# A change to a kernel

A Trainium2 kernel in raw Bass. Each change is traced through the code before it is run; then its result is given, and at the end why.

## The inputs

From the reference program:

~~~python
kernel_name = 'mk_hybrid_d1_jaxref_r4_432eb4'
~~~

The reference program's inputs, by name, type and shape:

~~~text
L0_attn_a_x: float32 [16, 512, 256]
L0_attn_a_ln1_w: float32 [256]
L0_attn_a_ln1_b: float32 [256]
L0_attn_a_ln2_w: float32 [256]
L0_attn_a_ln2_b: float32 [256]
L0_attn_a_time_decay: float32 [256]
L0_attn_a_time_first: float32 [256]
L0_attn_a_time_mix_k: float32 [1, 1, 256]
L0_attn_a_time_mix_v: float32 [1, 1, 256]
L0_attn_a_time_mix_r: float32 [1, 1, 256]
L0_attn_a_w_key: float32 [256, 256]
L0_attn_a_w_value: float32 [256, 256]
L0_attn_a_w_recept: float32 [256, 256]
L0_attn_a_w_output: float32 [256, 256]
L0_attn_a_f_time_mix_k: float32 [1, 1, 256]
L0_attn_a_f_time_mix_r: float32 [1, 1, 256]
L0_attn_a_f_w_key: float32 [256, 1024]
L0_attn_a_f_w_recept: float32 [256, 256]
L0_attn_a_f_w_value: float32 [1024, 256]
L0_attn_b_conv_w: float32 [256, 1, 4]
L0_attn_b_conv_b: float32 [256]
L0_attn_b_W_r: float32 [256, 256]
L0_attn_b_b_r: float32 [256]
L0_attn_b_W_i: float32 [256, 256]
L0_attn_b_b_i: float32 [256]
L0_attn_b_log_a: float32 [256]
L0_attn_b_W_out: float32 [256, 256]
L0_attn_b_gamma: float32 [256]
L0_ffn_scores: float32 [1024, 8]
L0_ffn_expert_weights: float32 [1024, 2]
L0_ffn_expert_indices: int32 [1024, 2]
L0_ffn_w1: float32 [8, 256, 1024]
L0_ffn_w2: float32 [8, 1024, 256]
L0_ffn_bias: float32 [256]
~~~

## The kernel

This version passes the check below. Parts that the changes do not touch are left out, as marked.

~~~python
import concourse.bass as bass
from concourse import mybir
from contextlib import ExitStack
F32 = mybir.dt.float32
F32R = mybir.dt.float32r
I32 = mybir.dt.int32
ALU = mybir.AluOpType
ACT = mybir.ActivationFunctionType
B, T, D = 16, 512, 256
P = 128
DC = D // P
TC = T // P
FF = 1024
FC = FF // P
E, TOPK = 8, 2
NB = 2
NTOK = NB * T
NASG = NTOK * TOPK
NCH = NTOK // P
NT = NASG // P + E - 1
# ... lines 21 to 24 left out
SPECIAL = 3
# ... lines 26 to 33 left out
        self.sem, self.names, self.runs = sem, names, runs
    def count(self, run, name):
        return run * len(self.names) + self.names.index(name) + 1
def await_step(eng, steps, run, name):
    if isinstance(run, int):
        if run < 0:
            return
        run = min(run, steps.runs - 1)
    eng.wait_ge(steps.sem, steps.count(run, name))
def numbered(name, n):
    return [f"{name}{k}" for k in range(n)]
def hybrid_kernel(nc, x, vecs, bias_row, gamma_row, w_key, w_value, w_recept, w_output, f_w_key, f_w_recept,
                  f_w_value, w_r_t, w_i_t, w_out_t, expert_weights, expert_indices, w1, w2, out):
    ctx = ExitStack()
    with ctx:
        def sb(name, shape, dt=F32):
            return ctx.enter_context(nc.sbuf_tensor(name, shape, dt))
        def sem(name):
            return ctx.enter_context(nc.semaphore(name))
        def steps(name, names, runs):
            return Steps(sem(name), names, runs)
        ident = sb("ident", [P, P])
# ... lines 56 to 77 left out
        x2_space = sb("x2_space", [P, 2, TC, D])
# ... lines 79 to 119 left out
        hid = sb("hid", [P, FC, T])
        sf = sb("sf", [P, TC, D])
        place_of_a = DC * (T + 3) + 3 * DC * T
# ... lines 123 to 126 left out
        space = sb("space", [P, place_of_a + 4 * DC * T])
# ... lines 128 to 135 left out
        fo = aa.rearrange("p a (b n) -> p (a b) n", n=D)
        fwk_whole = space[:, 0:DC * FF].rearrange("p (c n) -> p c n", c=DC)
        gw_whole = space[:, DC * FF:DC * FF + 2 * DC * D].rearrange("p (g c n) -> p g c n", g=2, c=DC)
        SET = DC * FF + FC * D
        expert_sets = [s_[:, 0:2 * SET].rearrange("p (s n) -> p s n", s=2) for s_ in (space, mix_space)]
        picked = space[:, place_of_a:place_of_a + NCH * TOPK * D].rearrange("p (c k n) -> p c k n", c=NCH, k=TOPK)
# ... lines 142 to 144 left out
        xf = sb("xf", [P, NCH, D])
        choice_w = sb("choice_w", [P, NCH, TOPK])
        slot_i = sb("slot_i", [P, NCH * TOPK], I32)
        token_id = sb("token_id", [P, NCH], I32)
        token_of_slot = sb("token_of_slot", [P, NT], I32)
        token_idx = sb("token_idx", [P, 1], I32)
        table = sb("table", [1, NT + E], I32)
        xs = sb("xs", [P, D])
        xst = sb("xst", [P, DC, P])
        ys = sb("ys", [P, D])
        square = ys
        lent = [x2_space[:].rearrange("p w a n -> p w (a n)"), dec[:].rearrange("p w a n -> p w (a n)")]
        tile_rows = [s_[:, 1] for s_ in lent]
        tile_cols = [s_[:, 0].rearrange("p (j n) -> p j n", n=P) for s_ in lent]
        xfn = [s_.rearrange("p w (c n) -> p (w c) n", n=D) for s_ in lent]
        psum = ctx.enter_context(nc.psum_tensor("psum", [P, 8, T], F32))
        bank_t = psum[:, 0:DC, :]
        ring = [psum[:, 2 + n, :] for n in range(4)]
        ring_rows = psum[:, 4:6, :]
# ... lines 164 to 171 stand in the diff
            note_at[0] += n
            return ys[0:E, note_at[0] - n:note_at[0]]
        ones_e, tile_no, past = note(NT), note(NT), note(NT)
        before = note(E)
        upto = note(E)
        expert_id, ntiles, ends, starts = note(1), note(1), note(1), note(1)
        ntiles_i = note(2).bitcast(I32)
        token_table = nc.dram_tensor("token_table", (NT * P, 1), I32, kind="Internal").ap()
        xf_rows = nc.dram_tensor("xf_rows", (NTOK, D), F32, kind="Internal").ap()
        ys_rows = nc.dram_tensor("ys_rows", (NT * P, D), F32, kind="Internal").ap()
# ... lines 182 to 205 left out
        ev1 = steps("ev1", numbered("e", DC), B)
        ev2 = steps("ev2", numbered("e", DC), B)
        ev3 = steps("ev3", numbered("x", DC) + numbered("c", DC), B)
        mix1 = steps("mix1", ["d"] + numbered("k", DC) + numbered("v", DC) + numbered("r", DC), B)
        mix2 = steps("mix2", ["d"] + numbered("k", DC) + ["hi", "lo"] + numbered("r", DC), B)
# ... lines 211 to 227 left out
        gates_out = steps("gates_out", numbered("r", DC) + numbered("i", DC) + numbered("a", DC) + ["ln", "sc"], B)
        rec = steps("rec", ["na", "om", "b", "h0", "h1"], B)
        rproj = steps("rproj", ["a", "o"], B)
        sumsq = steps("sumsq", numbered("s", TC), B)
        fin = steps("fin", ["ms"] + numbered("f", TC), B)
        fin_pow = steps("fin_pow", ["p"], B)
        res = steps("res", ["o"], B)
        gin = steps("gin", ["in"], B)
        route = steps("route", ["idx", "one", "rank", "n", "nf", "ni", "start", "end", "tab0", "pos", "past", "tab1",
                                "slot"], 1)
        route_pe = steps("route_pe", ["ends", "slots", "experts"], 1)
        idx_loaded = sem("idx_loaded")
        table_zeroed = sem("table_zeroed")
        table_written = sem("table_written")
# ... lines 242 to 246 left out
        expert_loaded = [sem(f"expert_loaded{n}") for n in range(2)]
        expert_ready = sem("expert_ready")
        gathered = sem("gathered")
        idx_copied = sem("idx_copied")
        xs_t = sem("xs_t")
        xst_ready = sem("xst_ready")
        up_done = sem("up_done")
        gelu_done = sem("gelu_done")
        hid_t = sem("hid_t")
        hidt_ready = sem("hidt_ready")
        tiles_done = sem("tiles_done")
        y_out = sem("y_out")
        y_stored = sem("y_stored")
# ... lines 260 to 275 left out
        def at(i, n):
            return isinstance(i, int) and i == n
        def rows_of(b):
            return xf[:, TC * b:TC * (b + 1), :] if isinstance(b, int) and b < NB else x2
# ... lines 280 to 283 left out
        def _(sp):
            def load_x(b):
                await_step(sp, ln1, b - 1, "st3")
                await_step(sp, keep_y, b - 1, "xb")
                src = x[b] if isinstance(b, int) else x[bass.DynSlice(b, 1)].rearrange("a t d -> (a t) d")
                sp.dma_start(x_in[:], src.rearrange("(c p) d -> p c d", p=P)).then_inc(x_loaded, 16)
            sp.dma_start(vec[:], vecs).then_inc(consts_loaded, 16)
            load_x(0)
            sp.dma_start(asg_i[:], expert_indices.rearrange("n k -> (n k)").partition_broadcast(E)).then_inc(idx_loaded, 16)
            for dst, src in ((wk[:], w_key), (wv[:], w_value), (wr[:], w_recept), (wo[:], w_output), (fwk_whole, f_w_key),
                             (fwr[:], f_w_recept), (fwv[:], f_w_value), (gw_whole[:, 0], w_r_t), (gw_whole[:, 1], w_i_t),
                             (gwo[:], w_out_t)):
                sp.dma_start(dst, src.rearrange("(c p) n -> p c n", p=P)).then_inc(weights_loaded, 16)
            sp.dma_start(bias[:], bias_row.partition_broadcast(P)).then_inc(weights_loaded, 16)
            sp.dma_start(gamma[:], gamma_row.partition_broadcast(P)).then_inc(weights_loaded, 16)
            sp.dma_start(choice_w[:], expert_weights.rearrange("(c p) k -> p c k", p=P)).then_inc(weights_loaded, 16)
            sp.wait_ge(consts_made, 8)
            sp.dma_start(token_table.rearrange("(p t) a -> p (t a)", p=P),
                         xs[:, 0:NT].bitcast(I32)).then_inc(table_zeroed, 16)
# ... lines 303 to 322 stand in the diff
                if at(i, SPECIAL):
                    normalised_out(0)
                    await_step(sp, fk, SPECIAL - 1, f"f{FC - 1}")
# ... lines 326 to 329 left out
                if has(i, -2, NB, B - 1):
                    await_step(sp, res, i - 2, "o")
                    dst = out[i - 2] if isinstance(i, int) else out[bass.DynSlice(i - 2, 1)].rearrange("a t d -> (a t) d")
                    sp.dma_start(dst.rearrange("(c p) d -> p c d", p=P), fo[:]).then_inc(out_stored, 16)
            def normalised_out(f):
                if f == 0:
                    sp.wait_ge(table_written, 16 * NCH * TOPK)
                    sp.dma_start(token_of_slot[:], token_table.rearrange("(t p) a -> p (t a)", p=P),
                                 allow_slow_non_contiguous=True).then_inc(table_loaded, 16)
# ... lines 339 to 347 stand in the diff
                    sp.wait_ge(tiles_done, last + (1 + f * NT))
                    load_expert(f, e)
                    announce_expert(f, e)
            turns(sp, turn)
            experts(1)
            for b in range(NB):
                await_step(sp, merged, 1, f"q{TC * (b + 1) - 1}")
                sp.dma_start(out[b].rearrange("(c p) d -> p c d", p=P), xf[:, TC * b:TC * (b + 1), :])\
                    .then_inc(out_stored, 16)
            sp.wait_ge(out_stored, 16 * B)
        @block.gpsimd
        def _(pool):
            pool.memset(ident[:], 0.0).then_inc(consts_made, 1)
            pool.memset(xs[:], 0.0).then_inc(consts_made, 1)
            pool.memset(half_neg[:], -0.5).then_inc(consts_made, 1)
            pool.memset(ones_e, 1.0).then_inc(consts_made, 1)
            pool.memset(before, 1.0).then_inc(consts_made, 1)
            pool.memset(upto, 1.0).then_inc(consts_made, 1)
            pool.iota(token_id[:], pattern=[[P, NCH]], base=0, channel_multiplier=1).then_inc(consts_made, 1)
            pool.wait_ge(consts_made, 7)
            pool.affine_select(out=ident[:], in_=ident[:], compare_op=ALU.not_equal, fill=1.0, base=0,
                               pattern=[[-1, P]], channel_multiplier=1).then_inc(consts_made, 1)
            pool.affine_select(out=before, in_=before, compare_op=ALU.is_gt, fill=0.0, base=0,
                               pattern=[[1, E]], channel_multiplier=-1).then_inc(consts_made, 1)
            pool.affine_select(out=upto, in_=upto, compare_op=ALU.is_ge, fill=0.0, base=0,
                               pattern=[[1, E]], channel_multiplier=-1).then_inc(consts_made, 1)
            pool.iota(expert_id, pattern=[[0, 1]], base=0, channel_multiplier=1,
# ... lines 375 to 381 left out
            pool.sem_inc(tiles_done, 1)
            pool.sem_inc(y_out, 1)
            pool.sem_inc(y_stored, 16)
            def power(dst, src, done):
                pool.tensor_tensor(dst, src, half_neg[:, 0:src.shape[1]], ALU.pow).then_inc(done, 1)
# ... lines 387 to 421 left out
            def norm3(b):
# ... lines 423 to 426 left out
                await_step(pool, tr_in, SPECIAL + 1 if isinstance(b, int) and b < NB else b + 2, "t")
                await_apart(pool, hat3.sem, hat3.count(b, "pow"))
                scale_rows(xhat[2], rows_of(b), 2, 0, hat3, b, "h")
            def keep3(b):
# ... lines 431 to 435 left out
                await_step(pool, res, b - 1, "o")
# ... lines 437 to 440 left out
            def gated_input(b):
                await_step(pool, gates_out, b, "i1")
                pool.tensor_tensor(ig[:], ig[:], cv[:], ALU.mult).then_inc(gin.sem, 1)
            def residual(b):
                await_step(pool, fin, b, f"f{TC - 1}")
                pool.tensor_tensor(rows_of(b) if isinstance(b, int) and b < NB else fo, fo, x2b, ALU.add).then_inc(res.sem, 1)
# ... lines 447 to 453 left out
            def squares(b):
                for j in range(FC):
                    await_step(pool, relu, b, f"f{j}")
                    pool.tensor_tensor(hid[:, j, :], hid[:, j, :], hid[:, j, :], ALU.mult).then_inc(sq.sem, 1)
            def turn(i):
# ... lines 459 to 462 left out
                if at(i, SPECIAL):
                    first_gather(0)
# ... lines 465 to 471 stand in the diff
                if at(i, SPECIAL + 1):
                    keep3(1)
# ... lines 474 to 478 left out
                if at(i, SPECIAL + 1):
                    mean_power(1)
# ... lines 481 to 490 stand in the diff
                if at(i, SPECIAL):
                    norm3(0)
# ... lines 493 to 508 left out
                    norm_power(0)
                if has(i, 1, 0, B - 1) and not at(i, SPECIAL):
# ... lines 511 to 525 stand in the diff
            def gather(t, n):
                src = token_of_slot[:, bass.DynSlice(t, 1)]
                pool.tensor_copy(token_idx[:], src).then_inc(idx_copied, 1)
                await_apart(pool, idx_copied, n + 1)
                pool.indirect_dma_start(out=xs[:], out_offset=None, in_=xf_rows,
                                        in_offset=bass.IndirectOffsetOnAxis(ap=token_idx[:, 0:1], axis=0)).then_inc(gathered, 16)
            def first_gather(f):
                if f == 0:
                    pool.wait_ge(table_loaded, 16)
                else:
# ... lines 536 to 545 stand in the diff
                    for k in range(TOPK):
                        n = c * TOPK + k
                        pool.indirect_dma_start(
# ... lines 549 to 556 stand in the diff
        def _(act):
            act.wait_ge(consts_loaded, 16)
# ... lines 559 to 565 left out
            def norm_out(dst, w, b, ev):
                for c in range(DC):
                    nc.scalar.activation(dst[:, c, 1:T + 1], bank_t[:, c, :], ACT.Identity, bias=col(b, c),
                                         scale=col(w, c)).then_inc(ev.sem, 1)
            def keys(b):
                await_step(act, wkv, b - 1, "out")
                for n, (name, dst) in enumerate((("k", kc), ("v", vc), ("r", sr))):
                    for c in range(DC):
                        await_step(act, kvr, b, f"{name}{c}")
                        nc.scalar.activation(dst[:, c, :], ring[(2 * n + c) % 4], ACT.Sigmoid if name == "r" else ACT.Copy)\
                            .then_inc(kvr_out.sem, 1)
            def conv_in(b):
                await_step(act, tr_rec, b, "t")
                await_step(act, gin, b - 1, "in")
                await_step(act, gates, b - 1, "i1")
                if at(b, 0):
                    act.wait_ge(cols_made, 6)
                for c in range(DC):
                    nc.scalar.activation(xc[:, c, 3:T + 3], bank_t[:, c, :], ACT.Copy).then_inc(ev3.sem, 1)
                for c in range(DC):
                    nc.scalar.activation(cv[:, c, :], bank_t[:, c, :], ACT.Identity, bias=col("conv_b", c),
                                         scale=col("conv3", c)).then_inc(ev3.sem, 1)
            def gates_in(b):
                await_step(act, rec, b - 1, "h1")
                await_step(act, res, b - 1, "o")
# ... lines 591 to 620 left out
            def relus(b, lo, hi):
                if lo == 0:
                    await_step(act, fv, b - 1, "v")
                for j in range(lo, hi):
                    await_step(act, fk, b, f"f{j}")
                    nc.scalar.activation(hid[:, j, :], ring[(j + 2) % 4], ACT.Relu).then_inc(relu.sem, 1)
            def turn(i):
                if at(i, 0):
                    act.wait_ge(weights_loaded, 13 * 16)
                    nc.scalar.activation(fwk[0][:], fwk_whole, ACT.Copy).then_inc(split_his, 1)
                    nc.scalar.activation(gw[0][:], gw_whole, ACT.Copy).then_inc(split_his, 1)
# ... lines 632 to 655 left out
                if channel:
                    relus(i - 1, 4, FC)
                if channel:
                    receptance(i - 1)
                if at(i, SPECIAL + 1):
# ... lines 661 to 667 stand in the diff
                    nc.scalar.activation(den[:], den[:], ACT.Ln).then_inc(wkv_act.sem, 1)
                    await_step(act, wkv_act, i, "ln")
# ... lines 670 to 674 left out
                if next_:
                    await_step(act, tr_in, i + 1, "t")
                    await_step(act, mix1, i, "r1")
                    norm_out(xn1, "ln1_w", "ln1_b", ev1)
                if at(i, SPECIAL + 1):
                    gates_in(i - 2)
                    nc.scalar.preload_act_table_set(LOG_EXP)
# ... lines 682 to 687 stand in the diff
                    await_step(act, mix2, i - 1, "r1")
                    norm_out(xn2, "ln2_w", "ln2_b", ev2)
                if at(i, SPECIAL):
# ... lines 691 to 693 left out
                    nc.scalar.preload_act_table_set(LOG_EXP)
                    decays(0)
# ... lines 696 to 722 stand in the diff
        def _(pe):
            pe.wait_ge(consts_made, 12)
            def transposes(src, st):
                for c in range(DC):
                    for k in range(TC):
                        last = nc.tensor.transpose(bank_t[:, c, k * P:(k + 1) * P], src[:, k, c * P:(c + 1) * P], ident[:])
                last.then_inc(st.sem, 1)
            def columns(dst, w, m, src, st):
                for c in range(DC):
                    last = nc.tensor.matmul(dst, w[:, c, m * P:(m + 1) * P], src[:, c, :], start=c == 0, stop=c == DC - 1)
                last.then_inc(st.sem, 1)
            def columns_split(dst, w, m, src, st):
                terms = [(c, a, b) for a, b in ((0, 0), (0, 1), (1, 0)) for c in range(DC)]
                for n, (c, a, b) in enumerate(terms):
                    last = nc.tensor.matmul(dst, w[a][:, c, m * P:(m + 1) * P], src[b][:, c, :], start=n == 0,
                                            stop=n == len(terms) - 1)
                last.then_inc(st.sem, 1)
            def rows(dst, src, w, chunks, st, tokens=range(TC)):
                for k in tokens:
                    for c in range(chunks):
                        last = nc.tensor.matmul(dst[:, k, :], src[:, c, k * P:(k + 1) * P], w[:, c, :],
                                                start=c == 0, stop=c == chunks - 1)
                last.then_inc(st.sem, 1)
            def turn(i):
                if at(i, SPECIAL + 1):
# ... lines 748 to 771 stand in the diff
                    await_step(pe, mix2, i - 1, "lo")
                    if at(i, 1):
                        pe.wait_ge(split_los, 2)
                    await_step(pe, gates_out, -1 if isinstance(i, int) and i <= SPECIAL else i - 3, "i1")
                    for j in range(FC):
                        if j < 4:
                            await_step(pe, kvr_out, i, ("v0", "v1", "r0", "r1")[j])
# ... lines 779 to 781 left out
                    await_step(pe, mix2, i - 1, "r1")
                    await_step(pe, relu, i - 1, f"f{FC - 3}")
                    rows(fr4, xfr, fwr, DC, fr)
                if at(i, SPECIAL + 1):
                    rec_products(1, i - 2)
                    transposes_rec(i - 2, i - 1)
# ... lines 788 to 794 stand in the diff
                    await_step(pe, ev3, -1 if isinstance(i, int) and i <= SPECIAL else i - 2, "c1")
                    if at(i, 1):
                        await_step(pe, route, 0, "slot")
                    transposes(xhat[0], tr_in)
                if has(i, -1, 0, B - 1):
                    await_step(pe, sq, i - 1, f"f{FC - 1}")
                    await_step(pe, fin, -1 if at(i, SPECIAL) else i - 3, f"f{TC - 1}")
                    rows(rows4, hid, fwv, FC, fv, range(TC // 2))
                if has(i, 0, 0, B - 1):
# ... lines 804 to 806 left out
                    await_step(pe, gates_out, 1 if at(i, SPECIAL + 1) else -1 if isinstance(i, int) and i < NB + 2 else i - 2, "i1")
                    rows(fr4, mixed, wo, DC, proj)
# ... lines 809 to 818 stand in the diff
                    await_step(pe, ev3, -1 if isinstance(i, int) and i <= SPECIAL else i - 2, "c1")
                    transposes(xhat[1], tr_mid)
# ... lines 821 to 826 left out
            def keys(b):
                if at(b, 0):
                    pe.wait_ge(weights_loaded, 13 * 16)
                await_step(pe, relu, b - 2, f"f{FC - 1}")
                await_step(pe, fr_out, b - 2, "s")
                await_step(pe, zsum, b - 1, "z")
                await_step(pe, gates_out, -1 if isinstance(b, int) and b <= SPECIAL + 1 else b - 3, "i1")
# ... lines 834 to 839 left out
            def transposes_rec(b, mid):
                await_step(pe, hat3, b, f"h{TC - 1}")
                await_step(pe, ev2, mid, "e1")
                await_step(pe, ev3, b - 1, "c1")
                transposes(xhat[2], tr_rec)
            def gate_products(b):
                await_step(pe, conv, b, "lo")
                await_step(pe, gates_out, b - 1, "i1")
                if at(b, 0):
                    await_step(pe, kvr_out, SPECIAL + 1, "r1")
                elif not at(b, 1):
                    await_step(pe, relu, b + 1, f"f{FC - 1}")
                for n in range(2):
                    if n and not (isinstance(b, int) and b < NB):
# ... lines 854 to 856 left out
            def rec_products(b, channel):
                await_step(pe, rec, b, "h1")
                await_step(pe, fin, b - 1, f"f{TC - 1}")
# ... lines 860 to 897 stand in the diff
                    await_step(pe, zsum, SPECIAL - 1, "z")
                    await_step(pe, relu, SPECIAL - 1, f"f{FC - 1}")
# ... lines 900 to 918 stand in the diff
            experts(1)
        @block.vector
        def _(dve):
# ... lines 922 to 1047 left out
            def route_first():
                dve.wait_ge(idx_loaded, 16)
                nc.vector.tensor_copy(rank, asg_i).then_inc(route.sem, 1)
                await_step(dve, route, 0, "idx")
                nc.vector.tensor_scalar(onehot, rank, expert_id, None, ALU.is_equal).then_inc(route.sem, 1)
                await_step(dve, route, 0, "one")
                nc.vector.tensor_tensor_scan(rank, ones_e[:, 0:1].to_broadcast([E, NASG]), onehot, 0.0,
                                             ALU.mult, ALU.add).then_inc(route.sem, 1)
                await_step(dve, route, 0, "rank")
                nc.vector.tensor_scalar(ntiles_i[:, 0:1], rank[:, NASG - 1:NASG], float(P - 1), None, ALU.add)\
                    .then_inc(route.sem, 1)
                await_step(dve, route, 0, "n")
                nc.vector.tensor_scalar(ntiles_i[:, 1:2], ntiles_i[:, 0:1], P.bit_length() - 1, None,
                                        ALU.logical_shift_right).then_inc(route.sem, 1)
                await_step(dve, route, 0, "nf")
                nc.vector.tensor_copy(ntiles, ntiles_i[:, 1:2]).then_inc(route.sem, 1)
            def route_second():
                await_step(dve, route_pe, 0, "ends")
                nc.vector.tensor_scalar(starts, psum[0:E, 0, 0:1], float(P), -1.0, ALU.mult, ALU.add).then_inc(route.sem, 1)
                nc.vector.tensor_copy(ends, psum[0:E, 0, 1:2]).then_inc(route.sem, 1)
                nc.vector.tensor_copy(table[0:1, NT:NT + E], psum[0:1, 0, 2:2 + E]).then_inc(route.sem, 1)
                await_step(dve, route, 0, "end")
                nc.vector.scalar_tensor_tensor(rank, rank, starts, onehot, ALU.add, ALU.mult).then_inc(route.sem, 1)
                nc.vector.tensor_scalar(past, tile_no, ends, None, ALU.is_ge).then_inc(route.sem, 1)
                await_step(dve, route_pe, 0, "experts")
                nc.vector.tensor_scalar(table[0:1, 0:NT], psum[0:1, 0, 40:40 + NT], float(E - 1), None, ALU.min)\
                    .then_inc(route.sem, 1)
                nc.vector.tensor_copy(slot_i[:], psum[:, 0, 16:16 + NCH * TOPK]).then_inc(route.sem, 1)
            def combine(b):
# ... lines 1077 to 1083 left out
                if not isinstance(b, int) or b > NB:
# ... lines 1085 to 1087 left out
            def third_stats(b):
                if isinstance(b, int) and b < NB:
# ... lines 1090 to 1094 left out
            def finish(b):
                await_step(dve, sumsq, b, f"s{TC - 1}")
                nc.vector.tensor_scalar(msq[:], ssq[:], 1.0 / D, EPS_RMS, ALU.mult, ALU.add).then_inc(fin.sem, 1)
                await_step(dve, fin_pow, b, "p")
                await_step(dve, res, b - 1, "o")
                early = isinstance(b, int) and b < NB
# ... lines 1101 to 1103 left out
                    nc.vector.scalar_tensor_tensor(fo[:, c, :], rows4[:, c, :], rms[:, c:c + 1], gamma[:],
                                                   ALU.mult, ALU.mult).then_inc(fin.sem, 1)
# ... lines 1106 to 1113 stand in the diff
                    mix_second(i - 1)
                if at(i, SPECIAL):
                    experts_rows(0)
                if now:
                    weights_of(i)
# ... lines 1119 to 1125 stand in the diff
                    recur(1)
                if next_:
                    dve.wait_ge(x_loaded, (i + 2) * 16)
                    await_step(dve, keep_y, i, "xb")
                    norm_stats(x_in, 0, ln1, i + 1, TC)
# ... lines 1131 to 1136 stand in the diff
                    finish(1)
                    convolve(i - 2)
                if now:
                    gated(i)
                if at(i, SPECIAL):
# ... lines 1142 to 1149 stand in the diff
                    await_step(dve, proj, i, "o")
                    await_step(dve, keep_y, i, "xb")
# ... lines 1152 to 1154 left out
                    norm_stats(z, 1, ln2, i, TC)
                if at(i, SPECIAL + 1):
# ... lines 1157 to 1165 stand in the diff
                    merge(0, 0)
                    third_stats(0)
# ... lines 1168 to 1172 left out
                    scales(0)
                    recur(0)
# ... lines 1175 to 1180 stand in the diff
                    convolve(1)
            def experts_norm(f):
                if f:
                    await_step(dve, res, 1, "o")
                else:
# ... lines 1186 to 1212 stand in the diff
            def merge(f, b):
                for c in range(TC * b, TC * (b + 1)):
                    nc.vector.tensor_tensor(xf[:, c, :], xf[:, c, :], bias[:], ALU.add).then_inc(merged.sem, 1)
                    dve.wait_ge(picks[c], 16 * TOPK * (f + 1))
# ... lines 1217 to 1224 left out
def kernel(**inputs):
# ... lines 1226 to 1238 left out
    packed = np.concatenate([v.reshape(2, 128).T for v in vectors], axis=1)
# ... lines 1240 to 1255 left out
~~~

## The check

Each version is built for the chip and then run in the instruction-level simulator with its race detector on. The run must end, and the outputs must be finite and agree with the reference within bounds. A version can fail by a data race, a semaphore race, a deadlock, NaN or inf, wrong values, a read of memory that it has not written, or a refusal by the build. The simulator fills memory that was never written with NaN and refuses most reads of bytes that still belong to an earlier tile. The race detector takes semaphore waits and drains, with what follows from them, as order. Queue order serves between TensorE's matmuls and transposes, except in the row-tile case below; on another engine it does not order a compute instruction's write after an earlier compute instruction's read, whatever the distance. It also counts as data races, when nothing orders them, two engines on one PSUM bank and 32-partition quadrant, reads included; two matmuls from different row tiles of one tiling mode into one bank and quadrant; and two Pool instructions in which different Q7 cores both read or both write the same 16 partitions, the cores being counted from each operand's start partition. A wait on an engine's compute instruction covers its earlier compute instructions. Most reads of SBUF or PSUM bytes last written under another tensor's name are refused, padding included.

## Change 1, to the kernel above

~~~diff
--- before.py
+++ after.py
@@ -164,8 +164,8 @@
         rows_out = psum[:, 6:8, :]
         rows4 = psum[:, 6:8, :].rearrange("p a (b n) -> p (a b) n", n=D)
         fr4 = psum[:, 4:6, :].rearrange("p a (b n) -> p (a b) n", n=D)
-        rank = hid[0:E, 0:4, :].rearrange("p a t -> p (a t)")
-        onehot = hid[0:E, 4:8, :].rearrange("p a t -> p (a t)")
+        rank = space[0:E, place_of_a:place_of_a + NASG]
+        onehot = x2_space[0:E].rearrange("p w c n -> p (w c n)")
         asg_i = onehot.bitcast(I32)
         note_at = [0]
         def note(n):
@@ -303,20 +303,21 @@
             def load_expert(f, e):
                 half = expert_sets[f][:, e % 2, :]
                 sp.dma_start(half[:, 0:DC * FF].rearrange("p (c n) -> p c n", c=DC),
-                             w1[e].rearrange("(c p) n -> p c n", p=P)).then_inc(expert_loaded[0], 16)
+                             w1[e].rearrange("(c p) n -> p c n", p=P)).then_inc(expert_loaded[e % 2], 16)
                 sp.dma_start(half[:, DC * FF:SET].rearrange("p (c n) -> p c n", c=FC),
-                             w2[e].rearrange("(c p) n -> p c n", p=P)).then_inc(expert_loaded[1], 16)
+                             w2[e].rearrange("(c p) n -> p c n", p=P)).then_inc(expert_loaded[e % 2], 16)
             def announce_expert(f, e):
-                for loaded in expert_loaded:
-                    sp.wait_ge(loaded, 16 * (f * E + e + 1))
+                sp.wait_ge(expert_loaded[e % 2], 32 * (f * E // 2 + e // 2 + 1))
                 sp.sem_inc(expert_ready, 1)
             def turn(i):
                 if at(i, B):
                     await_step(sp, proj, B - 1, "o")
                     load_expert(1, 0)
+                    normalised_out(1)
                     await_step(sp, fr, B - 1, "f")
                     load_expert(1, 1)
-                    normalised_out(1)
+                    announce_expert(1, 0)
+                    announce_expert(1, 1)
                 if at(i, 1):
                     sp.wait_ge(split_los, 2)
                     load_expert(0, 0)
@@ -339,9 +340,9 @@
                 await_step(sp, hatf, f, f"h{NCH - 1}")
                 sp.dma_start(xf_rows.rearrange("(c p) d -> p c d", p=P), xfn[f]).then_inc(xf_stored, 16)
             def experts(f):
-                announce_expert(f, 0)
-                announce_expert(f, 1)
                 if f == 0:
+                    announce_expert(f, 0)
+                    announce_expert(f, 1)
                     await_step(sp, route, 0, "tab1")
                 for e in range(2, E):
                     last = sp.value_load(table[0:1, NT + e - 2:NT + e - 1], min_val=0, max_val=NT)
@@ -465,7 +466,7 @@
                     squares(i - 1)
                     weighted(i)
                     norm1(i + 1)
-                    more_gathers(0)
+                    more_gathers(0, 1)
                     picking(0, 0)
                     norm2(i)
                     picking(0, 1)
@@ -481,10 +482,27 @@
                     residual(1)
                 if has(i, 1, 0, B - 1) and not at(i, SPECIAL):
                     norm1(i + 1)
+                if at(i, SPECIAL - 1):
+                    await_step(pool, route, 0, "slot")
+                    pool.wait_ge(table_zeroed, 16)
+                    for c in range(NCH):
+                        for k in range(TOPK):
+                            n = c * TOPK + k
+                            pool.indirect_dma_start(
+                                out=token_table, out_offset=bass.IndirectOffsetOnAxis(ap=slot_i[:, n:n + 1], axis=0),
+                                in_=token_id[:, c:c + 1], in_offset=None).then_inc(table_written, 16)
                 if has(i, -2, NB, B - 1):
                     keep3(i - 2)
+                    if at(i, B):
+                        first_gather(1)
+                    if at(i, B + 1):
+                        later_gather(1, 2)
                     gated_input(i - 2)
-                if at(i, B):
+                    if at(i, B):
+                        later_gather(1, 1)
+                    if at(i, B + 1):
+                        later_gather(1, 3)
+                if at(i, B - 1):
                     norm_power(1)
                 if has(i, 0, 0, B - 1) and not at(i, SPECIAL):
                     norm2(i)
@@ -511,15 +529,6 @@
                     if at(i, -1):
                         pool.wait_ge(weights_loaded, 13 * 16)
                     keep1(i + 1)
-                if at(i, 1):
-                    await_step(pool, route, 0, "slot")
-                    pool.wait_ge(table_zeroed, 16)
-                    for c in range(NCH):
-                        for k in range(TOPK):
-                            n = c * TOPK + k
-                            pool.indirect_dma_start(
-                                out=token_table, out_offset=bass.IndirectOffsetOnAxis(ap=slot_i[:, n:n + 1], axis=0),
-                                in_=token_id[:, c:c + 1], in_offset=None).then_inc(table_written, 16)
             def norm_power(f):
                 await_step(pool, lnf, f, "v0")
                 pool.tensor_tensor(rstd[3][:, 0:NCH], varis[3][:, 0:NCH], half_neg[:, 0:NCH], ALU.pow).then_inc(powf, 1)
@@ -536,10 +545,12 @@
                     pool.wait_ge(xs_t, NT)
                 pool.wait_ge(xf_stored, 16 * (f + 1))
                 gather(0, f * NT)
-            def more_gathers(f):
-                with pool.Fori(1, NT) as t:
-                    pool.wait_ge(xs_t, t + f * NT)
-                    gather(t, t + f * NT)
+            def later_gather(f, t):
+                pool.wait_ge(xs_t, t + f * NT)
+                gather(t, t + f * NT)
+            def more_gathers(f, start):
+                with pool.Fori(start, NT) as t:
+                    later_gather(f, t)
             def picking(f, b):
                 pool.wait_ge(y_stored, 16 * (NT * (f + 1) + 1))
                 for c in range(TC * b, TC * (b + 1)):
@@ -549,8 +560,7 @@
                             out=picked[:, c, k, :], out_offset=None, in_=ys_rows,
                             in_offset=bass.IndirectOffsetOnAxis(ap=slot_i[:, n:n + 1], axis=0)).then_inc(picks[c], 16)
             turns(pool, turn)
-            first_gather(1)
-            more_gathers(1)
+            more_gathers(1, 4)
             for b in range(NB):
                 picking(1, b)
         @block.scalar
@@ -661,7 +671,12 @@
                     sums_of_squares(1)
                     conv_in(i - 2)
                 elif recur:
+                    if at(i, B + 1):
+                        hidden(1, 1)
+                        rows_back(1, 0)
                     gates_in(i - 2)
+                if at(i, SPECIAL):
+                    hidden(0, 0)
                 nc.scalar.preload_act_table_set(LOG_EXP)
                 if now:
                     await_step(act, wkv, i, "den")
@@ -682,6 +697,12 @@
                     decays(i - 2)
                 if recur:
                     root(i - 2)
+                    if at(i, B):
+                        hidden(1, 0)
+                    if at(i, B + 1):
+                        hidden(1, 2)
+                        rows_back(1, 1)
+                        act.wait_ge(y_stored, 16 * (NT + 3))
                     sums_of_squares(i - 2)
                 if now:
                     await_step(act, tr_mid, i, "t")
@@ -696,27 +717,25 @@
                     root(0)
                     sums_of_squares(0)
                     conv_in(1)
+            def hidden(f, t):
+                act.wait_ge(up_done, t + (1 + f * NT))
+                if f or not isinstance(t, int):
+                    act.wait_ge(hid_t, t + f * NT)
+                nc.scalar.activation(tile_rows[f], psum[:, 2:4, :].rearrange("p a t -> p (a t)"),
+                                     ACT.Gelu).then_inc(gelu_done, 1)
+            def rows_back(f, t):
+                base = f * NT
+                act.wait_ge(tiles_done, t + (2 + base))
+                act.wait_ge(y_stored, (t + (1 + base)) * 16)
+                nc.scalar.activation(ys[:], psum[:, 1, 0:D], ACT.Copy).then_inc(y_out, 1)
+                act.wait_ge(y_out, t + (2 + base))
+                dst = ys_rows[t * P:(t + 1) * P, :] if isinstance(t, int) else ys_rows[bass.DynSlice(t * P, P), :]
+                act.dma_start(dst, ys[:]).then_inc(y_stored, 16)
             def experts(f):
-                base = f * NT
-                def hidden(t):
-                    act.wait_ge(up_done, t + (1 + base))
-                    nc.scalar.activation(tile_rows[f], psum[:, 2:4, :].rearrange("p a t -> p (a t)"),
-                                         ACT.Gelu).then_inc(gelu_done, 1)
-                def rows_back(t):
-                    act.wait_ge(tiles_done, t + (2 + base))
-                    act.wait_ge(y_stored, (t + (1 + base)) * 16)
-                    nc.scalar.activation(ys[:], psum[:, 6, 0:D], ACT.Copy).then_inc(y_out, 1)
-                    act.wait_ge(y_out, t + (2 + base))
-                    dst = ys_rows[t * P:(t + 1) * P, :] if isinstance(t, int) else ys_rows[bass.DynSlice(t * P, P), :]
-                    act.dma_start(dst, ys[:]).then_inc(y_stored, 16)
-                if f:
-                    act.wait_ge(hid_t, base)
-                hidden(0)
-                with act.Fori(1, NT) as t:
-                    act.wait_ge(hid_t, t + base)
-                    hidden(t)
-                    rows_back(t - 1)
-                rows_back(NT - 1)
+                with act.Fori(3 if f else 1, NT) as t:
+                    hidden(f, t)
+                    rows_back(f, t - 1)
+                rows_back(f, NT - 1)
             turns(act, turn)
             experts(1)
         @block.tensor
@@ -748,24 +767,6 @@
                     gate_products(1)
                 elif has(i, 0, 0, B - 1):
                     keys(i)
-                if at(i, 1):
-                    await_step(pe, route, 0, "ni")
-                    await_step(pe, ev1, 1, "e1")
-                    await_step(pe, ev2, 0, "e1")
-                    nc.tensor.matmul(psum[0:E, 0, 0:1], before, ntiles, start=True, stop=True)
-                    nc.tensor.matmul(psum[0:E, 0, 1:2], upto, ntiles, start=True, stop=True)
-                    nc.tensor.matmul(psum[0:1, 0, 2:2 + E], ntiles, upto, start=True, stop=True).then_inc(route_pe.sem, 1)
-                    await_step(pe, route, 0, "pos")
-                    by_token = rank.rearrange("e (c p k) -> e c k p", p=P, k=TOPK)
-                    for c in range(NCH):
-                        for k in range(TOPK):
-                            n = 16 + c * TOPK + k
-                            last = nc.tensor.matmul(psum[:, 0, n:n + 1], by_token[:, c, k, :], ones_e[:, 0:1],
-                                                    start=True, stop=True)
-                    last.then_inc(route_pe.sem, 1)
-                    await_step(pe, route, 0, "past")
-                    nc.tensor.matmul(psum[0:1, 0, 40:40 + NT], ones_e[:, 0:1], past, start=True, stop=True)\
-                        .then_inc(route_pe.sem, 1)
                 if has(i, -2, NB, B - 1) and not at(i, SPECIAL + 1):
                     transposes_rec(i - 2, i - 1)
                 if has(i, -1, 0, B - 1):
@@ -788,7 +789,40 @@
                 if at(i, SPECIAL):
                     experts(0)
                 elif has(i, -2, NB, B - 1) and not at(i, SPECIAL + 1):
+                    if at(i, B + 1):
+                        await_step(pe, ev3, B - 1, "c1")
+                        tile_in(1, 1)
+                        up(1, 1)
+                        down(1, 0)
+                        pe.wait_ge(gelu_done, NT + 2)
+                        pe.wait_ge(hidt_ready, NT + 1)
                     gate_products(i - 2)
+                    if at(i, B):
+                        tile_in(1, 0)
+                    if at(i, B + 1):
+                        await_step(pe, gates_out, B - 1, "i1")
+                        turn_hidden(1, 1)
+                        tile_in(1, 2)
+                        up(1, 2)
+                        down(1, 1)
+                if at(i, 1):
+                    await_step(pe, route, 0, "ni")
+                    await_step(pe, ev1, 1, "e1")
+                    await_step(pe, ev2, 0, "e1")
+                    nc.tensor.matmul(psum[0:E, 0, 0:1], before, ntiles, start=True, stop=True)
+                    nc.tensor.matmul(psum[0:E, 0, 1:2], upto, ntiles, start=True, stop=True)
+                    nc.tensor.matmul(psum[0:1, 0, 2:2 + E], ntiles, upto, start=True, stop=True).then_inc(route_pe.sem, 1)
+                    await_step(pe, route, 0, "pos")
+                    by_token = rank.rearrange("e (c p k) -> e c k p", p=P, k=TOPK)
+                    for c in range(NCH):
+                        for k in range(TOPK):
+                            n = 16 + c * TOPK + k
+                            last = nc.tensor.matmul(psum[:, 0, n:n + 1], by_token[:, c, k, :], ones_e[:, 0:1],
+                                                    start=True, stop=True)
+                    last.then_inc(route_pe.sem, 1)
+                    await_step(pe, route, 0, "past")
+                    nc.tensor.matmul(psum[0:1, 0, 40:40 + NT], ones_e[:, 0:1], past, start=True, stop=True)\
+                        .then_inc(route_pe.sem, 1)
                 if has(i, 1, 0, B - 1):
                     await_step(pe, hat1, i + 1, f"h{TC - 1}")
                     await_step(pe, ev2, i - 1, "e1")
@@ -809,10 +843,15 @@
                 if at(i, SPECIAL + 1):
                     await_step(pe, zsum, i, "z")
                     gate_products(i - 2)
+                if at(i, B):
+                    await_step(pe, gates_out, B - 2, "i1")
+                    up(1, 0)
                 if has(i, -1, 0, B - 1):
                     rows(rows4, hid, fwv, FC, fv, range(TC // 2, TC))
                 if has(i, -2, NB, B - 1):
                     rec_products(i - 2, i - 1)
+                if at(i, B):
+                    turn_hidden(1, 0)
                 if has(i, 0, 0, B - 1):
                     await_step(pe, hat2, i, f"h{TC - 1}")
                     await_step(pe, ev1, i + 1, "e1")
@@ -860,38 +899,38 @@
                 for half, name in enumerate(("a", "g")):
                     await_step(pe, comb, channel, name)
                     rows(rows4, hs, gwo, DC, rproj, range(half * TC // 2, (half + 1) * TC // 2))
+            def tile_in(f, t):
+                pe.wait_ge(gathered, (t + (1 + f * NT)) * 16)
+                for c in range(DC):
+                    last = nc.tensor.transpose(psum[:, 0, c * P:(c + 1) * P], xs[:, c * P:(c + 1) * P], ident[:])
+                last.then_inc(xs_t, 1)
+            def up(f, t):
+                pe.wait_ge(xst_ready, t + (1 + f * NT))
+                e = pe.value_load(table[0:1, bass.DynSlice(t, 1)], min_val=0, max_val=E - 1)
+                pe.wait_ge(expert_ready, e + (1 + f * E))
+                for h in range(FF // T):
+                    for c in range(DC):
+                        w = expert_sets[f][:, bass.DynSlice(e % 2, 1), c * FF + h * T:c * FF + (h + 1) * T]
+                        last = nc.tensor.matmul(psum[:, 2 + h, :], xst[:, c, :], w.rearrange("p a n -> p (a n)"),
+                                                start=c == 0, stop=c == DC - 1)
+                last.then_inc(up_done, 1)
+            def turn_hidden(f, t):
+                pe.wait_ge(gelu_done, t + (1 + f * NT))
+                for j in range(FC):
+                    last = nc.tensor.transpose(psum[:, 4 + j // 4, (j % 4) * P:(j % 4 + 1) * P],
+                                               tile_rows[f][:, j * P:(j + 1) * P], ident[:])
+                last.then_inc(hid_t, 1)
+            def down(f, t):
+                pe.wait_ge(hidt_ready, t + (1 + f * NT))
+                pe.wait_ge(y_out, t + (1 + f * NT))
+                e = pe.value_load(table[0:1, bass.DynSlice(t, 1)], min_val=0, max_val=E - 1)
+                for j in range(FC):
+                    w = expert_sets[f][:, bass.DynSlice(e % 2, 1), DC * FF + j * D:DC * FF + (j + 1) * D]
+                    last = nc.tensor.matmul(psum[:, 1, 0:D], tile_cols[f][:, j, :], w.rearrange("p a n -> p (a n)"),
+                                            start=j == 0, stop=j == FC - 1)
+                last.then_inc(tiles_done, 1)
             def experts(f):
                 base = f * NT
-                def tile_in(t):
-                    pe.wait_ge(gathered, (t + (1 + base)) * 16)
-                    for c in range(DC):
-                        last = nc.tensor.transpose(psum[:, 0, c * P:(c + 1) * P], xs[:, c * P:(c + 1) * P], ident[:])
-                    last.then_inc(xs_t, 1)
-                def up(t):
-                    pe.wait_ge(xst_ready, t + (1 + base))
-                    e = pe.value_load(table[0:1, bass.DynSlice(t, 1)], min_val=0, max_val=E - 1)
-                    pe.wait_ge(expert_ready, e + (1 + f * E))
-                    for h in range(FF // T):
-                        for c in range(DC):
-                            w = expert_sets[f][:, bass.DynSlice(e % 2, 1), c * FF + h * T:c * FF + (h + 1) * T]
-                            last = nc.tensor.matmul(psum[:, 2 + h, :], xst[:, c, :], w.rearrange("p a n -> p (a n)"),
-                                                    start=c == 0, stop=c == DC - 1)
-                    last.then_inc(up_done, 1)
-                def turn_hidden(t):
-                    pe.wait_ge(gelu_done, t + (1 + base))
-                    for j in range(FC):
-                        last = nc.tensor.transpose(psum[:, 4 + j // 4, (j % 4) * P:(j % 4 + 1) * P],
-                                                   tile_rows[f][:, j * P:(j + 1) * P], ident[:])
-                    last.then_inc(hid_t, 1)
-                def down(t):
-                    pe.wait_ge(hidt_ready, t + (1 + base))
-                    pe.wait_ge(y_out, t + (1 + base))
-                    e = pe.value_load(table[0:1, bass.DynSlice(t, 1)], min_val=0, max_val=E - 1)
-                    for j in range(FC):
-                        w = expert_sets[f][:, bass.DynSlice(e % 2, 1), DC * FF + j * D:DC * FF + (j + 1) * D]
-                        last = nc.tensor.matmul(psum[:, 6, 0:D], tile_cols[f][:, j, :], w.rearrange("p a n -> p (a n)"),
-                                                start=j == 0, stop=j == FC - 1)
-                    last.then_inc(tiles_done, 1)
                 if f == 0:
                     await_step(pe, ev1, SPECIAL, "e1")
                     await_step(pe, ev2, SPECIAL - 1, "e1")
@@ -900,19 +939,15 @@
                     await_step(pe, fr_out, SPECIAL - 1, "s")
                     await_step(pe, comb, SPECIAL - 2, "x")
                     await_step(pe, route, 0, "tab1")
-                else:
-                    await_step(pe, ev3, B - 1, "c1")
-                    await_step(pe, gates_out, B - 1, "i1")
-                    await_step(pe, res, B - 1, "o")
-                tile_in(0)
-                up(0)
-                with pe.Fori(1, NT) as t:
-                    tile_in(t)
-                    turn_hidden(t - 1)
-                    up(t)
-                    down(t - 1)
-                turn_hidden(NT - 1)
-                down(NT - 1)
+                    tile_in(f, 0)
+                    up(f, 0)
+                with pe.Fori(3 if f else 1, NT) as t:
+                    tile_in(f, t)
+                    turn_hidden(f, t - 1)
+                    up(f, t)
+                    down(f, t - 1)
+                turn_hidden(f, NT - 1)
+                down(f, NT - 1)
                 pe.wait_ge(y_out, NT + 1 + base)
                 pe.wait_ge(hidt_ready, NT + base)
             turns(pe, turn)
@@ -1106,8 +1141,6 @@
             def turn(i):
                 now, next_, channel, recurs = (has(i, 0, 0, B - 1), has(i, 1, 0, B - 1), has(i, -1, 0, B - 1),
                                                has(i, -2, NB, B - 1))
-                if at(i, 1):
-                    route_second()
                 if at(i, SPECIAL):
                     experts_norm(0)
                 if channel and not at(i, SPECIAL + 1):
@@ -1119,7 +1152,17 @@
                 if at(i, SPECIAL + 1):
                     scales(1)
                 elif recurs:
+                    if at(i, B + 1):
+                        tile_columns(1, 1)
                     convolve(i - 2)
+                if at(i, B - 1):
+                    experts_norm(1)
+                if at(i, B):
+                    experts_rows(1)
+                    tile_columns(1, 0)
+                if at(i, B + 1):
+                    hidden_columns(1, 1)
+                    tile_columns(1, 2)
                 if now:
                     sums(i)
                 if at(i, SPECIAL + 1):
@@ -1131,6 +1174,12 @@
                     await_step(dve, ln1, i + 1, "v0")
                     nc.vector.tensor_scalar(varis[0][:, TC:2 * TC], moments[0][:, 0:TC, 1], 1.0 + EPS, EPS * EPS,
                                             ALU.mult, ALU.add).then_inc(ln1.sem, 1)
+                if at(i, -1):
+                    route_first()
+                if at(i, 1):
+                    route_second()
+                if at(i, SPECIAL):
+                    tile_columns(0, 0)
                 if now:
                     quotient(i)
                 if at(i, SPECIAL + 1):
@@ -1142,8 +1191,6 @@
                     experts(0)
                 if recurs and not at(i, SPECIAL + 1):
                     scales(i - 2)
-                if at(i, 0):
-                    route_first()
                 if next_:
                     mix_first(i + 1)
                 if now:
@@ -1157,9 +1204,6 @@
                     scales(i - 2)
                 if recurs:
                     recur(i - 2)
-                if at(i, B):
-                    experts_norm(1)
-                    experts_rows(1)
                 if channel and not at(i, SPECIAL):
                     combine(i - 1)
                 if at(i, SPECIAL):
@@ -1175,6 +1219,8 @@
                     finish(0)
                 if has(i, -1, NB, B - 1):
                     third_stats(i - 1)
+                if at(i, B):
+                    hidden_columns(1, 0)
                 if recurs:
                     finish(i - 2)
                 if at(i, SPECIAL):
@@ -1186,27 +1232,30 @@
                     await_step(dve, comb, NB - 1, "x")
                 norm_stats(xf, 3, lnf, f, NCH)
             def experts_rows(f):
+                if f:
+                    await_step(dve, mix2, B - 1, "r1")
                 dve.wait_ge(powf, f + 1)
                 for c in range(NCH):
                     nc.vector.tensor_scalar(xfn[f][:, c, :], xf[:, c, :], negmean[3][:, c:c + 1], rstd[3][:, c:c + 1],
                                             ALU.add, ALU.mult).then_inc(hatf.sem, 1)
+            def tile_columns(f, t):
+                base = f * NT
+                dve.wait_ge(xs_t, t + (1 + base))
+                if f or not isinstance(t, int):
+                    dve.wait_ge(up_done, t + base)
+                nc.vector.tensor_copy(xst[:].rearrange("p a n -> p (a n)"), psum[:, 0, 0:D]).then_inc(xst_ready, 1)
+            def hidden_columns(f, t):
+                base = f * NT
+                dve.wait_ge(hid_t, t + (1 + base))
+                dve.wait_ge(tiles_done, t + (1 + base))
+                nc.vector.tensor_copy(tile_cols[f].rearrange("p j n -> p (j n)"), psum[:, 4:6, :].rearrange("p a t -> p (a t)"))\
+                    .then_inc(hidt_ready, 1)
             def experts(f):
                 base = f * NT
-                def tile(t):
-                    dve.wait_ge(xs_t, t + (1 + base))
-                    if f or not isinstance(t, int):
-                        dve.wait_ge(up_done, t + base)
-                    nc.vector.tensor_copy(xst[:].rearrange("p a n -> p (a n)"), psum[:, 0, 0:D]).then_inc(xst_ready, 1)
-                def hidden(t):
-                    dve.wait_ge(hid_t, t + (1 + base))
-                    dve.wait_ge(tiles_done, t + (1 + base))
-                    nc.vector.tensor_copy(tile_cols[f].rearrange("p j n -> p (j n)"), psum[:, 4:6, :].rearrange("p a t -> p (a t)"))\
-                        .then_inc(hidt_ready, 1)
-                tile(0)
-                with dve.Fori(1, NT) as t:
-                    tile(t)
-                    hidden(t - 1)
-                hidden(NT - 1)
+                with dve.Fori(3 if f else 1, NT) as t:
+                    tile_columns(f, t)
+                    hidden_columns(f, t - 1)
+                hidden_columns(f, NT - 1)
                 dve.wait_ge(tiles_done, NT + 1 + base)
                 if f == 0:
                     nc.vector.memset(xc[:, :, 0:3], 0.0).then_inc(cols_made, 1)
~~~

### Trace

1. Diff in order.
- `rank` moves from `hid` to `space[0:E, 4102:6150]`; `onehot`/`asg_i` move to `x2_space`, 2·4·256 = 2048 columns, equal to NASG.
- SP: `expert_loaded` is indexed by expert parity; at turn 16, `normalised_out(1)` sits between the two loads and both announcements follow.
- Pool: token scatter moves from turn 1 to 2; `norm_power(1)` to 15; tile gathers 0–1 to turn 16 and 2–3 to 17; the loop starts at 4.
- ACT: `hidden`/`rows_back` are lifted out, tiles 0–2 peeled; the down result is read from bank 1, not 6.
- PE: routing matmuls move later in turn 1; tiles 0–2 of f=1 go into turns 16 and 17; the down product writes bank 1.
- DVE: `route_first` moves to turn -1, `route_second` later in turn 1; `experts_norm(1)` to 15, `experts_rows(1)` earlier in 16, column copies peeled.

2. Spaces. `place_of_a` = 2·515 + 3072 = 4102 and `space` is 8198 wide, so `rank` fits. The raw weights end at 2048 + 1024 = 3072, and expert (0,0) fills 0:4096, so the turn-1 load misses `rank`. Expert (0,1) fills 4096:8192 and would hit it. The turn-1 branch ends at `load_expert(0, 0)`, and the next code is the SPECIAL branch with `await_step(sp, fk, SPECIAL - 1, ...)`. PE's `fk` of batch 2 follows the routing matmuls. The load of (0,1) and some other tenants of `space` are in left-out lines; no printed line shows an overlap in time.

3. Does batch data strike `onehot`? `rows_of(b)` gives `xf` for b = 0 and 1, so its uses of `x2` begin at b = 2. Routing ends in turn 1, and `transposes(xhat[0], tr_in)` there waits for route "slot". `asg_i` is copied to `rank` before "idx", and only then is `onehot` written.

4. `route_first` at turn -1 reads `expert_id` and `ones_e`, made by Pool. The function waits `idx_loaded` alone, which says nothing of Pool. Formerly `mix_first(0)` came first, behind PE's `pe.wait_ge(consts_made, 12)` through the normalisation chain; now routing precedes it. Is Pool's work still ordered? The DVE prologue, lines 922 to 1047, is left out, and a `consts_made` wait there would close this. The printed lines do not settle it; this remains open.

5. Routing in turn 1. PE waits "ni", `ev1` of 1 and `ev2` of 0 before bank 0, so ACT's reads there are past. DVE reaches `route_second` after `sums(1)` and `norm_stats(2)`; PE's `keys(1)` and batch-0 products precede routing. DVE copies the bank before "pos", PE adds the slot columns, and DVE reads again after "experts". The order alternates by semaphore. The scatter in turn 2 keeps its "slot" and `table_zeroed` waits, and SP still waits for `16 * NCH * TOPK`.

6. Loading counts. For f=0 parity 0, e=0 needs 32, e=2 needs 64, e=6 needs 128; f=1, e=0 needs 32·(4+1) = 160. Each expert has two DMAs of 16. Each same-parity load follows the announcement of the previous one, so partial counts cannot mix. This heeds the Trainium skill's DMA page, where only the full increments mean landed data.

7. f=0 at turn 3. Pool gathers tile 0, PE transposes, DVE's `tile_columns(0, 0)` supplies `xst_ready`, and PE's `up(0, 0)` feeds ACT's `hidden(0, 0)` before the logarithm. `tile_columns` precedes `gated`, which needs that logarithm, so there is no cycle. Loops from 1 use the old counts.

8. Can `experts_rows(1)` damage `dec`? It waits `mix2` of 15 "r1" and `powf` 2. `experts_norm(1)` at turn 15 still has `res` of 1; Pool then supplies `powf`. SP stores the rows, and `first_gather(1)` waits for `xf_stored` 32. `tile_rows[1]` and `tile_cols[1]` are written only after a gather, behind that read of `dec`.

9. Turn 16 on PE. `gate_products(14)` waits `conv` "lo", which follows ACT's bank reads, then `tile_in(1, 0)` writes bank 0. `up(1, 0)` waits `gates_out` of 14 "i1" before banks 2 and 3. ACT runs `hidden(1, 0)` after `root(14)` with `up_done` NT+1 and `hid_t` NT. `rec_products` precedes `turn_hidden(1, 0)`; its `comb` waits are served by `combine(15)`, ahead of `hidden_columns(1, 0)` on DVE. Banks 4 and 5 are free because `gelu_done` NT+1 also covers ACT's earlier receptance read. Pool's second gather waits `xs_t` NT+1, a step PE reaches before it needs `squares(15)`. No cycle appears.

10. Turn 17. After `ev3` of 15, PE does `tile_in(1, 1)`, `up(1, 1)` and `down(1, 0)`, then waits `gelu_done` NT+2 and `hidt_ready` NT+1 before gates reuse banks 2–5. ACT's `hidden(1, 1)` needs `hid_t` NT+1, already given; `rows_back(1, 0)` needs `tiles_done` NT+2. DVE's `tile_columns(1, 1)` precedes `convolve(15)`, so `up` can proceed. After `gates_out` of 15 come `turn_hidden(1, 1)`, `tile_in(1, 2)`, `up(1, 2)`, and `down(1, 1)` waiting `y_out` NT+2. Pool's `later_gather(1, 2)` needs `xs_t` NT+2, and `later_gather(1, 3)` NT+3; both arrive.

11. `ys` is also `square`. Before `sums_of_squares(15)`, ACT waits `y_stored` 16·(NT+3). The initial 16 plus NT + 2 stores makes exactly that, so both new DMAs have read `ys`.

12. Loop entry: PE takes tile 3 and turns hidden 2, ACT does hidden 3 and row 2, DVE columns 3 and hidden 2, Pool starts at 4. Last trip t = NT-1 = 22 (NT = 16+7 = 23), and the tails handle 22. The removed PE wait on `res` guarded the final rows; bank 6 is no longer written, while `ev3` and `gates_out` waits have moved into turn 17.

13. Early `up` calls need their expert announced before SP leaves its turns. Only experts 0 and 1 are. With 2048 assignments over 8 experts, tiles 0–2 ordinarily belong to them; the drawn indices are not printed.

14. Weighing: the peeled pipeline counts agree. The riskiest access is `route_first` reading Pool's constants at turn -1, a possible data race if the hidden DVE prologue lacks the wait. Among f=1 hazards, `act.wait_ge(y_stored, 16 * (NT + 3))` closes the sharpest one. A pass is expected, with that reservation.

Verdict before the run: it passes the check (chance of passing: 62 in 100).

### Result

The version passed the check.

## Why change 1 passed

A near version failed with a data race:

~~~text
RaceCondition: Single-core race (core 0)
WRITE(ys) without proper synchronization with prior op READ(ys) that updates y_stored to 416, but this WRITE only waited on y_stored >= 400. The prior op is SDMA packets on HWDGE queue of Activation (qActDynamicHW) engines 0,1,2,3,4,5,6,7,8,9,10,11,12,13,14,15 (#24 on engine 0).
Prior Instruction I-2150 : ACT DMACopy wait:S[y_out]>=26 out=[dt.float32@ys_rows_set+32768:[[256, 128], [1, 256]]] in=[dt.float32@ys_set:[[256, 128], [1, 256]]] queue=qActDynamicHW mode=Copy oob_is_err=True cce_op=AluOpType.bypass single_packet=False ant_dge_precooked=True  update:S[y_stored]+=16
[cut]
~~~

From that version to this one:

~~~diff
--- before.py
+++ after.py
@@ -703,4 +703,5 @@
                         hidden(1, 2)
                         rows_back(1, 1)
+                        act.wait_ge(y_stored, 16 * (NT + 3))
                     sums_of_squares(i - 2)
                 if now:
~~~

The weakest place is `ys`, which has two users in turn `B + 1`. `square = ys` lends it to the batch work as scratch, and `rows_back` stages each expert tile in it before `act.dma_start(dst, ys[:])`. Two peeled tiles of f=1 now run between batch stages in turn `B + 1`, with `sums_of_squares(i - 2)` right after `rows_back(1, 1)`.

NT is 23. The `rows_back(1, 1)` call waits `y_stored` for 16·25 = 400, which covers the store of tile 0 but not its own. Its own DMA brings `y_stored` to 416, and it may still be reading `ys` when ACT goes on. Issue on the ACT queue does not order a later ACT write after that read; per the Trainium skill's DMA page, only the full semaphore count shows the transfer done.

The near version lacked only `act.wait_ge(y_stored, 16 * (NT + 3))`. Its message matches: I-2150 waits `y_out` 26, reads `ys`, writes at element 32768 = 128·256 (tile 1) and raises `y_stored` to 416, while the later write waited only for 400. The message does not name the writer; it is likely the scratch write of `sums_of_squares`, whose body is not printed. The added wait is 16·26 = 416, so both peeled stores have read `ys` before it is reused. The message and the code decide this.

On a chip. No chip run of this version is shown, and a pass in the simulator leaves that open.

The trace in hindsight. The forecast was right. Step 11 decided it: it saw that `ys` is also `square` and recounted the initial 16 plus NT + 2 stores as 16·(NT+3) = 416, the very count the near version missed.

Step 4 rested on the left-out DVE prologue, and step 13 guessed at the drawn indices. The pass settles both for this build and these inputs only; other routings were not run. Step 2 also leaned on left-out tenants of `space`.

To carry over. When tiles of a later phase are peeled into earlier turns, check each staging buffer that also serves as scratch: before the scratch write, the wait must reach the full count of the last store that reads the buffer, not that of the store before it.
